# A change to a kernel

A Trainium2 kernel in raw Bass. Each change is traced through the code before it is run; then its result is given, and at the end why.

## The inputs

From the reference program:

~~~python
kernel_name = 'mk_decoder_postln_d2_seqx_r4_1d9c9b'
~~~

The reference program's inputs, by name, type and shape:

~~~text
x: float32 [4, 512, 256]
ctx_1024: float32 [4, 512, 256]
L0_attn_W_in: float32 [256, 256]
L0_attn_b_in: float32 [256]
L0_attn_W_lam: float32 [256, 256]
L0_attn_b_lam: float32 [256]
L0_attn_W_gate: float32 [256, 256]
L0_attn_b_gate: float32 [256]
L0_attn_W_out: float32 [256, 256]
L0_attn_b_out: float32 [256]
L0_attn_gamma: float32 [256]
L0_attn_beta: float32 [256]
L0_xattn_W_ih: float32 [1024, 512]
L0_xattn_W_hh: float32 [1024, 256]
L0_xattn_b_ih: float32 [1024]
L0_xattn_b_hh: float32 [1024]
L0_xattn_Wq: float32 [256, 256]
L0_xattn_Wout: float32 [256, 512]
L0_xattn_b_out: float32 [256]
L0_ffn_router_w: float32 [256, 8]
L0_ffn_router_b: float32 [8]
L0_ffn_we_gate: float32 [8, 256, 256]
L0_ffn_we_up: float32 [8, 256, 256]
L0_ffn_we_down: float32 [8, 256, 256]
L1_attn_x_r: float32 [256]
L1_attn_x_w: float32 [256]
L1_attn_x_k: float32 [256]
L1_attn_x_v: float32 [256]
L1_attn_x_a: float32 [256]
L1_attn_x_g: float32 [256]
L1_attn_k_k: float32 [256]
L1_attn_k_a: float32 [256]
L1_attn_r_k: float32 [16, 16]
L1_attn_W_r: float32 [256, 256]
L1_attn_W_k: float32 [256, 256]
L1_attn_W_v: float32 [256, 256]
L1_attn_W_o: float32 [256, 256]
L1_attn_w_lora_a: float32 [256, 64]
L1_attn_w_lora_b: float32 [64, 256]
L1_attn_w_lora_bias: float32 [256]
L1_attn_a_lora_a: float32 [256, 64]
L1_attn_a_lora_b: float32 [64, 256]
L1_attn_a_lora_bias: float32 [256]
L1_attn_g_lora_a: float32 [256, 128]
L1_attn_g_lora_b: float32 [128, 256]
L1_attn_g_lora_bias: float32 [256]
L1_attn_gn_weight: float32 [256]
L1_attn_gn_bias: float32 [256]
L1_xattn_Wq: float32 [256, 256]
L1_xattn_bq: float32 [256]
L1_xattn_Wk: float32 [256, 256]
L1_xattn_bk: float32 [256]
L1_xattn_Wv: float32 [256, 256]
L1_xattn_bv: float32 [256]
L1_ffn_gate_w: float32 [4, 256]
L1_ffn_eg: float32 [4, 688, 256]
L1_ffn_eu: float32 [4, 688, 256]
L1_ffn_ed: float32 [4, 256, 688]
L1_ffn_sg: float32 [688, 256]
L1_ffn_su: float32 [688, 256]
L1_ffn_sd: float32 [256, 688]
~~~

## The kernel

This version passes the check below. Parts that the changes do not touch are left out, as marked.

~~~python
import math
from contextlib import ExitStack
import numpy as np
import concourse.bass as bass
from concourse import mybir
F32 = mybir.dt.float32
F32R = mybir.dt.float32r
ALU = mybir.AluOpType
ACT = mybir.ActivationFunctionType
AX_X = mybir.AxisListType.X
P = 128
BATCH, SEQ, DIM = 4, 512, 256
KC = DIM // P
TOK = BATCH * SEQ
NB = 512
BLOCKS = TOK // NB
QUARTERS = 4
STRIP = P // QUARTERS
SHIFT = BATCH
LN_EPS = 1e-5
class Scope:
    def __init__(self, nc):
        self.nc = nc
        self.stack = ExitStack()
        self.running = ExitStack()
        self.sems = []
    def __enter__(self):
        return self
    def __exit__(self, *exc):
        self.running.close()
        if self.sems:
            numbers = sorted(x.num for x in self.sems)
            with self.nc.Block() as block:
                @block.sync
                def _(sp):
                    first = numbers[0]
                    for n, after in zip(numbers, [*numbers[1:], None]):
                        if after != n + 1:
                            sp.sem_clear(range(first, n + 1))
                            first = after
        return self.stack.__exit__(*exc)
    def sb(self, name, shape, dtype=F32):
        return self.stack.enter_context(self.nc.sbuf_tensor(name, shape, dtype))
    def ps(self, name, shape):
        return self.stack.enter_context(self.nc.psum_tensor(name, shape, F32))
    def sem(self, name):
        self.sems.append(self.stack.enter_context(self.nc.semaphore(name)))
        return self.sems[-1]
    def block(self):
        return self.running.enter_context(self.nc.Block())
def over_chunks(ap, n=KC):
    return ap.unsqueeze(1).to_broadcast([ap.shape[0], n, ap.shape[1]])
class LayerNorm:
    def __init__(self, s, name, mean_ps, var_ps, width=NB):
        self.mean_ps, self.var_ps = mean_ps, var_ps
        self.d = s.sb(f"{name}_d", [P, KC, width])
        self.sq = s.sb(f"{name}_sq", [P, KC, width])
        self.rstd = s.sb(f"{name}_rstd", [P, width])
        self.y_ready = s.sem(f"{name}_y_ready")
        self.mean_ready = s.sem(f"{name}_mean_ready")
        self.d_ready = s.sem(f"{name}_d_ready")
        self.sq_ready = s.sem(f"{name}_sq_ready")
# ... lines 63 to 86 stand in the diff
        return dve.tensor_tensor(out, self.d[:, :, :], over_chunks(self.rstd[:, :]), ALU.mult)
def recurrence_phase(nc, d, g):
    with Scope(nc) as s:
        w = {m: s.sb(f"rec_w_{m}", [P, KC, DIM]) for m in ("in", "gate", "lam", "out")}
        b = {m: s.sb(f"rec_b_{m}", [P, KC]) for m in ("in", "gate", "lam", "out")}
        gamma = s.sb("rec_gamma", [P, KC])
        beta = s.sb("rec_beta", [P, KC])
        inp = s.sb("rec_inp", [P, KC, NB])
        gate = s.sb("rec_gate", [P, KC, NB])
        lam = s.sb("rec_lam", [P, KC, NB])
        neg_u = s.sb("rec_neg_u", [P, KC, NB])
# ... lines 98 to 109 stand in the diff
        hg_ready = s.sem("rec_hg_ready")
# ... lines 111 to 168 stand in the diff
                dve.memset(lam[:, :, :].rearrange("p k (t b) -> p k t b", b=BATCH)[:, :, :, 0:1], 0.0)\
                   .then_inc(lam_zeroed, 1)
                dve.wait_ge(lam_zeroed, i + 1)
                dve.tensor_tensor_scan(hid[:, :, :].rearrange("p k n -> p (k n)"),
# ... lines 173 to 191 stand in the diff
            pool.memset(g.eps[:, :], LN_EPS).then_inc(g.consts, 1)
            pool.memset(g.spread[:, :, :], 0.0).then_inc(g.consts, 1)
            pool.wait_ge(g.consts, 3)
            for q in range(QUARTERS):
                pool.memset(g.spread[q * STRIP:q * STRIP + 1, q, :], 1.0)
HID = 256
GATES = 4
SRC = 512
SC = SRC // P
QW = HID // QUARTERS
UNROLL = 4
TILES = TOK // P
GATE_W = GATES * HID
XROWS = TOK + UNROLL * BATCH
def quarters(ap):
    return ap.rearrange("p (j c) -> p j c", j=QUARTERS)
def attention_lstm_phase(nc, d, g, next_weights):
    xg_dram = nc.dram_tensor("xg_rows", [XROWS, GATE_W], F32, kind="Internal").ap()
    with Scope(nc) as s:
        w_attn = s.sb("lstm_w_attn", [P, KC, GATE_W])
        w_hid = s.sb("lstm_w_hid", [P, KC, GATE_W])
        w_out_h = s.sb("lstm_w_out_h", [P, KC, DIM])
        keys = s.sb("lstm_keys", [P, KC, TOK])
        values = s.sb("lstm_values", [P, BATCH * SC, DIM])
        ident = s.sb("lstm_ident", [P, P])
        sel_batch = s.sb("lstm_sel_batch", [P, BATCH])
        with Scope(nc) as q:
            w_x = q.sb("lstm_w_x", [P, KC, GATE_W])
            w_q = q.sb("lstm_w_q", [P, KC, HID])
            w_out_c = q.sb("lstm_w_out_c", [P, KC, DIM])
            b_out = q.sb("lstm_b_out", [P, DIM])
            b_x = q.sb("lstm_b_x", [P, GATE_W])
            b_h = q.sb("lstm_b_h", [P, GATE_W])
            x_tile = q.sb("lstm_x_tile", [P, 2, KC, P])
            xg_tile = q.sb("lstm_xg_tile", [P, 2, GATE_W])
            loaded = q.sem("lstm_loaded")
            LOADS = 11
            def load(sp):
                loads = [(w_q[:, :, :], d["lstm_w_q"]), (w_out_c[:, :, :], d["lstm_w_out_c"]),
# ... lines 231 to 237 left out
                for dst, src in loads:
                    sp.dma_start(dst, src).then_inc(loaded, 16)
                assert len(loads) == LOADS
            norm_phase(nc, g, "ln_recurrence", load)
            big_ps = q.ps("lstm_big_ps", [P, 2, NB])
            xg_ps = q.ps("lstm_xg_ps", [P, 2, GATE_W])
# ... lines 244 to 255 left out
            def _(sp):
                sp.wait_ge(bias_sum, 2)
                sp.dma_start(xg_dram[TOK:XROWS, :], b_x[0:XROWS - TOK, :]).then_inc(bias_stored, 16)
                for u in range(2):
                    sp.sem_inc(xg_stored[u], 16)
                with sp.Fori(0, TILES // 2) as i:
                    for u in range(2):
                        sp.wait_ge(xg_read, 2 * i + u + 3)
                        sp.dma_start(xg_dram[bass.ds((2 * i + u) * P, P), :], xg_tile[:, u, :])\
# ... lines 265 to 269 left out
            def _(pe):
                pe.wait_ge(loaded, 16 * LOADS)
                n = 0
                for o in range(KC):
                    for b in range(BATCH):
                        if n >= 2:
                            pe.wait_ge(keys_read, n - 1)
                        for k in range(KC):
                            mm = pe.matmul(big_ps[:, n % 2, :], w_q[:, k, o * P:(o + 1) * P],
                                           g.ctxT[:, k, b * SRC:(b + 1) * SRC], start=(k == 0), stop=(k == KC - 1))
                        mm.then_inc(kv_ready, 1)
                        n += 1
                for c in range(BATCH * SC):
# ... lines 283 to 286 left out
                    for k in range(KC):
                        mm = pe.matmul(big_ps[:, n % 2, 0:DIM], g.ctxT[:, k, c * P:(c + 1) * P], w_out_c[:, k, :],
# ... lines 289 to 292 left out
                pe.sem_inc(xg_ready, 2)
                with pe.Fori(0, TILES // 2) as i:
# ... lines 295 to 310 left out
            def _(pool):
                with pool.Fori(0, TILES // 2) as i:
                    for u in range(2):
                        pool.wait_ge(xg_ready, 2 * i + 2)
                        pool.tensor_copy(x_tile[:, u, :, :], g.xT[:, :, bass.ds(SHIFT + (2 * i + u) * P, P)])\
                            .then_inc(x_copied, 1)
            @block.vector
            def _(dve):
                dve.wait_ge(loaded, 16 * LOADS)
                dve.tensor_tensor(b_x[:, :], b_x[:, :], b_h[:, :], ALU.add).then_inc(bias_sum, 1)
                for w, f in ((w_x, 0.5), (w_attn, 0.5), (w_hid, 0.25)):
                    for k in range(KC):
                        cols = quarters(w[:, k, :])[:, :, 0:3 * QW]
                        dve.tensor_scalar(cols, cols, f, None, ALU.mult)
                for k in range(KC):
                    cols = quarters(w_hid[:, k, :])[:, :, 3 * QW:]
                    dve.tensor_scalar(cols, cols, 0.5, None, ALU.mult)
                dve.tensor_scalar(w_out_h[:, :, :], w_out_h[:, :, :], 0.5, None, ALU.mult).then_inc(scaled, 1)
                dve.wait_ge(bias_sum, 1)
                cols = quarters(b_x[:, :])[:, :, 0:3 * QW]
                dve.tensor_scalar(cols, cols, 0.5, None, ALU.mult).then_inc(bias_sum, 1)
                for c in range(BATCH * SC):
                    n = KC * BATCH + c
                    dve.wait_ge(kv_ready, n + 1)
                    dve.tensor_tensor(values[:, c, :], big_ps[:, n % 2, 0:DIM], b_out[:, :], ALU.add).then_inc(values_read, 1)
                dve.wait_ge(bias_sum, 2)
                dve.sem_inc(xg_read, 2)
                with dve.Fori(0, TILES // 2) as i:
                    for u in range(2):
                        dve.wait_ge(xg_ready, 2 * i + u + 3)
                        dve.wait_ge(xg_stored[u], 16 * (i + 1))
                        dve.tensor_tensor(xg_tile[:, u, :], xg_ps[:, u, :], b_x[:, :], ALU.add).then_inc(xg_read, 1)
        HALF_SRC = SRC // 2
        with Scope(nc) as q:
            xg = q.sb("lstm_xg", [P, UNROLL, GATE_W])
            attn = q.sb("lstm_attn", [P, KC, BATCH])
            hid = q.sb("lstm_hid", [P, KC, STRIP])
# ... lines 348 to 363 left out
            ifg_ps = q.ps("lstm_ifg_ps", [P, NB])[:, 0:3 * QW]
            attn_banks = q.ps("lstm_attn_ps", [P, KC, NB])
            attn_ps = attn_banks[:, :, 0:BATCH]
            score_ps = q.ps("lstm_score_ps", [P, 2, NB])
            alpha_ps = q.ps("lstm_alpha_ps", [P, 2, HALF_SRC])
            out_ps = q.ps("lstm_out_ps", [P, 2, NB])
            o_gate_ps = out_ps[:, 0, DIM:DIM + QW]
# ... lines 371 to 401 left out
            def x_rows(t):
                return xg_dram[bass.ds(t * BATCH, BATCH), :]
            @block.sync
            def _(sp):
# ... lines 406 to 410 left out
                with sp.Fori(0, SEQ // UNROLL) as i:
# ... lines 412 to 418 left out
            def _(pe):
                def rows_of(ps, j):
                    return ps[j * STRIP:j * STRIP + BATCH, :]
# ... lines 422 to 434 left out
                def o_sums(u):
# ... lines 436 to 438 left out
                    for w, col in ((w_hid, hid), (w_attn, attn)):
# ... lines 440 to 444 left out
                def batch_rows(ps, n, b):
                    return ps[b * STRIP:b * STRIP + 1, 0:n]
                def output_part(o, k):
                    pe.matmul(attn_ps[:, o, :], w_out_h[:, k, o * P:(o + 1) * P], hid[:, k, 0:BATCH],
# ... lines 449 to 454 left out
                def context_part(half, n):
                    c = 2 * half + n
                    for b in range(BATCH):
                        mm = pe.matmul(batch_rows(out_ps[:, half, :], DIM, b), alpha[:, c, b:b + 1],
# ... lines 459 to 463 left out
                for k in range(KC):
                    gate_part(0, w_hid, hid, k, False)
                with pe.Fori(0, SEQ // UNROLL) as i:
                    for u in range(UNROLL):
# ... lines 468 to 477 left out
                        for half in range(2):
                            for k in range(KC):
                                for b in range(BATCH):
                                    lo = b * SRC + half * HALF_SRC
                                    mm = pe.matmul(batch_rows(score_ps[:, half, :], HALF_SRC, b), hid[:, k, b:b + 1],
# ... lines 483 to 496 left out
                        gate_part(u + 1, w_hid, hid, 0, False)
# ... lines 498 to 502 left out
                        gate_part(u + 1, w_hid, hid, 1, False)
# ... lines 504 to 507 left out
            def _(act):
                act.wait_ge(zeroed, 1)
                act.activation(tanh_c[:, :], cell[:, GATES, :], ACT.Tanh)
                act.sem_inc(attn_ready, 1)
                with act.Fori(0, SEQ // UNROLL) as i:
                    for u in range(UNROLL):
# ... lines 514 to 521 left out
                        for half in range(2):
                            act.wait_ge(max_ready, 2 * t + half + 1)
                            act.activation(expo[:, half, :], score_ps[:, half, 0:HALF_SRC], ACT.Exp, bias=neg_max[:, half:half + 1],
                                           accum_out=total[:, half:half + 1]).then_inc(exp_ready, 1)
                        act.wait_ge(max_all_ready, t + 1)
                        act.activation(shrink[:, :], neg_max[:, :], ACT.Exp, scale=-1.0, bias=neg_max_all[:, :])\
# ... lines 528 to 532 left out
            def _(dve):
# ... lines 534 to 537 left out
                for ps in (ifg_ps, score_ps[:, :, :], out_ps[:, :, :]):
                    dve.memset(ps, 0.0)
                dve.memset(cell[:, :, :], 0.0)
                dve.memset(hid[:, :, :], 0.0)
                dve.memset(attn[:, :, :], 0.0).then_inc(zeroed, 1)
                with dve.Fori(0, SEQ // UNROLL) as i:
                    for u in range(UNROLL):
                        t = i * UNROLL + u
                        dve.wait_ge(ifg_tanh, t + 1)
                        dve.scalar_tensor_tensor(out=uv[:, :, :], in0=cell[:, 1:3, :], scalar=1.0,
                                                 in1=cell[:, 3:5, :], op0=ALU.add, op1=ALU.mult).then_inc(uv_ready, 1)
                        dve.wait_ge(uv_ready, t + 1)
                        dve.scalar_tensor_tensor(out=cell[:, GATES, :], in0=uv[:, 1, :], scalar=0.5,
                                                 in1=uv[:, 0, :], op0=ALU.mult, op1=ALU.add).then_inc(c_ready, 1)
                        dve.wait_ge(c_tanh, t + 1)
                        dve.wait_ge(o_tanh, t + 1)
                        dve.scalar_tensor_tensor(out=h_row[:, :], in0=cell[:, 0, :], scalar=1.0,
                                                 in1=tanh_c[:, :], op0=ALU.add, op1=ALU.mult).then_inc(h_row_ready, 1)
                        dve.wait_ge(h_row_ready, t + 1)
                        dve.transpose(hid[:, :, :], h_row[:, :].rearrange("p (k c) -> p k c", k=KC)).then_inc(h_ready, 1)
# ... lines 558 to 567 left out
                        dve.tensor_tensor(total_sum[:, :], shrunk[:, 0:1], shrunk[:, 1:2], ALU.add).then_inc(total_ready, 1)
# ... lines 569 to 575 left out
                        dve.tensor_scalar(first_row[:, :], out_ps[:, 0, 0:DIM], factor[:, 0:1], None, ALU.mult)\
# ... lines 577 to 579 left out
                        for k in range(KC):
                            cols = slice(k * P, (k + 1) * P)
                            dve.scalar_tensor_tensor(out=out_row[:, cols], in0=out_ps[:, 1, cols], scalar=factor[:, 1:2],
                                                     in1=first_row[:, cols], op0=ALU.mult, op1=ALU.add).then_inc(out_row_ready, 1)
            @block.gpsimd
            def _(pool):
                pool.memset(xg[:, :, :], 0.0).then_inc(xg_zeroed, 1)
                pool.sem_inc(attn_kept, 1)
                with pool.Fori(0, SEQ // UNROLL) as i:
                    for u in range(UNROLL):
                        t = i * UNROLL + u
                        cols = g.xT[:, :, bass.ds(SHIFT + t * BATCH, BATCH)]
                        pool.wait_ge(attn_ready, t + 2)
                        pool.tensor_tensor(cols, cols, attn[:, :, :], ALU.add).then_inc(attn_kept, 1)
def norm_phase(nc, g, name, load=None, out=None):
    QT = NB // QUARTERS
    with Scope(nc) as s:
        mean_ps = s.ps(f"{name}_mean_ps", [P, BLOCKS, NB])
        var_ps = s.ps(f"{name}_var_ps", [P, 2, NB])[:, :, 0:QT]
        rstd_ps = s.ps(f"{name}_rstd_ps", [P, 2, NB])
        d = s.sb(f"{name}_d", [P, BLOCKS, KC, NB])
        sq = s.sb(f"{name}_sq", [P, BLOCKS, KC, NB])
        rstd = s.sb(f"{name}_rstd", [P, BLOCKS, QT])
        mean_ready = s.sem(f"{name}_mean_ready")
        d_ready = s.sem(f"{name}_d_ready")
        sq_ready = s.sem(f"{name}_sq_ready")
# ... lines 606 to 609 left out
        x_done = s.sem(f"{name}_x_done")
        stored = s.sem(f"{name}_stored")
        block = s.block()
        def x_cols(i):
            return g.xT[:, :, SHIFT + i * NB:SHIFT + (i + 1) * NB]
        @block.sync
        def _(sp):
            if load is not None:
                load(sp)
            if out is not None:
                for i in range(BLOCKS):
                    sp.wait_ge(x_done, i + 1)
                    sp.dma_start(out[:, :, i * NB:(i + 1) * NB], x_cols(i)).then_inc(stored, 16)
                sp.wait_ge(stored, 16 * BLOCKS)
        @block.tensor
        def _(pe):
            def means(i):
                for k in range(KC):
                    mm = pe.matmul(mean_ps[:, i, :], g.mean_mat[:, :], x_cols(i)[:, k, :], start=(k == 0), stop=(k == KC - 1))
                mm.then_inc(mean_ready, 1)
            def variances(i):
                pe.wait_ge(sq_ready, i + 1)
                if i >= 2:
                    pe.wait_ge(std_ready, i - 1)
                for k in range(KC):
                    for q in range(QUARTERS):
                        mm = pe.matmul(var_ps[q * STRIP:(q + 1) * STRIP, i % 2, :], g.mean_mat[:, 0:STRIP],
                                       sq[:, i, k, q * QT:(q + 1) * QT], start=(k == 0), stop=(k == KC - 1))
                mm.then_inc(var_ready, 1)
            def spread_rstd(i):
                pe.wait_ge(rstd_ready, i + 1)
                if i >= 2:
                    pe.wait_ge(x_done, i - 1)
# ... lines 643 to 646 left out
            for i in range(BLOCKS):
                if i + 1 < BLOCKS:
# ... lines 649 to 652 left out
            spread_rstd(BLOCKS - 1)
        @block.scalar
        def _(act):
            def squares(i):
                act.wait_ge(d_ready, i + 1)
                act.activation(sq[:, i, :, :], d[:, i, :, :], ACT.Square).then_inc(sq_ready, 1)
            squares(0)
            for i in range(BLOCKS):
                if i + 1 < BLOCKS:
                    squares(i + 1)
                act.wait_ge(var_ready, i + 1)
                act.activation(rstd[:, i, :], var_ps[:, i % 2, :], ACT.Sqrt, bias=g.eps[:, :]).then_inc(std_ready, 1)
        @block.vector
        def _(dve):
            def deviation(i):
                dve.wait_ge(mean_ready, i + 1)
                dve.tensor_tensor(d[:, i, :, :], x_cols(i), over_chunks(mean_ps[:, i, :]), ALU.subtract).then_inc(d_ready, 1)
            def result(i):
                dve.wait_ge(spread, i + 1)
                dve.tensor_tensor(x_cols(i), d[:, i, :, :], over_chunks(rstd_ps[:, i % 2, :]), ALU.mult).then_inc(x_done, 1)
            deviation(0)
            for i in range(BLOCKS):
                if i + 1 < BLOCKS:
                    deviation(i + 1)
                if i > 0:
                    result(i - 1)
                dve.wait_ge(std_ready, i + 1)
                dve.reciprocal(rstd[:, i, :], rstd[:, i, :]).then_inc(rstd_ready, 1)
            result(BLOCKS - 1)
TOP = 2
TB = NB // P
class Router:
# ... lines 685 to 693 left out
        self.before = s.sb(f"{name}_before", [P, E, E])
# ... lines 695 to 730 left out
    def keep_logits(self, act, n, bias):
        act.wait_ge(self.logit_rows_summed, n + 1)
        act.activation(self.logit_rows[:, :], self.rows_ps, ACT.Identity, bias=bias).then_inc(self.logit_rows_ready, 1)
    def keep_weights(self, act, n):
# ... lines 735 to 737 left out
        act.copy(self.weight_rows[:, bass.ds(n * NB, NB)], self.rows_ps).then_inc(self.weight_rows_ready, 1)
    def vector(self, dve, n):
        E, at = self.n, [0]
        def then(ins):
            at[0] += 1
            ins.then_inc(self.step, 1)
            dve.wait_ge(self.step, n * self.STEPS + at[0])
        def spread(ap):
            return ap.unsqueeze(2).to_broadcast([P, TB, E])
        def own(ap):
            return ap.unsqueeze(3).to_broadcast([P, TB, E, E])
        def other(ap):
            return ap.unsqueeze(2).to_broadcast([P, TB, E, E])
        dve.wait_ge(self.logits_turned, n + 1)
        then(dve.tensor_copy(self.logits[:, :, :], self.cols_ps))
        then(dve.tensor_reduce(self.total[:, :], self.logits[:, :, :], AX_X, ALU.max))
        dve.tensor_tensor(self.expo[:, :, :], self.logits[:, :, :], spread(self.total[:, :]), ALU.subtract)\
           .then_inc(self.shifted, 1)
        dve.wait_ge(self.expo_ready, n + 1)
        if self.softmax_first:
            then(dve.tensor_reduce(self.total[:, :], self.expo[:, :, :], AX_X, ALU.add))
            then(dve.reciprocal(self.total[:, :], self.total[:, :]))
            then(dve.tensor_tensor(self.expo[:, :, :], self.expo[:, :, :], spread(self.total[:, :]), ALU.mult))
        ranked = self.expo[:, :, :] if self.softmax_first else self.logits[:, :, :]
        dve.tensor_tensor(self.above[:, :, :, :], other(ranked), own(ranked), ALU.is_gt)
        then(dve.tensor_tensor(self.same[:, :, :, :], other(ranked), own(ranked), ALU.is_equal))
        then(dve.tensor_tensor(self.same[:, :, :, :], self.same[:, :, :, :],
                               self.before[:, :, :].unsqueeze(1).to_broadcast([P, TB, E, E]), ALU.mult))
        then(dve.tensor_tensor(self.above[:, :, :, :], self.above[:, :, :, :], self.same[:, :, :, :], ALU.add))
        then(dve.tensor_reduce(self.rank[:, :, :], self.above[:, :, :, :], AX_X, ALU.add))
        then(dve.tensor_scalar(self.rank[:, :, :], self.rank[:, :, :], float(TOP), None, ALU.is_lt))
        then(dve.tensor_tensor(self.weights[:, :, :], self.rank[:, :, :], self.expo[:, :, :], ALU.mult))
        then(dve.tensor_reduce(self.total[:, :], self.weights[:, :, :], AX_X, ALU.add))
        if self.softmax_first:
            then(dve.tensor_scalar(self.total[:, :], self.total[:, :], 1e-20, None, ALU.add))
        then(dve.reciprocal(self.total[:, :], self.total[:, :]))
        dve.tensor_tensor(self.weights[:, :, :], self.weights[:, :, :], spread(self.total[:, :]), ALU.mult)\
           .then_inc(self.weights_ready, 1)
        assert at[0] == self.STEPS
# ... lines 777 to 785 left out
class RawWeights:
    LOADS = 4
# ... lines 788 to 791 left out
        self.loaded = [s.sem(f"{x.name}_raw_loaded{n}") for n in range(2)]
    def load(self, sp, ei):
        x, buf, e = self.x, ei % 2, self.x.order[ei]
        for m, name in enumerate(("gate", "up")):
# ... lines 796 to 799 left out
        kept = self.down[:, buf, :].rearrange("p (c n) -> p c n", c=x.chunks)
        sp.dma_start(kept[0:x.rows, 0:x.chunks - 1, :], down[0:full, :].rearrange("(c p) n -> p c n", p=x.rows))\
          .then_inc(self.loaded[buf], 16)
        sp.dma_start(kept[0:x.last_rows, x.chunks - 1, :], down[full:x.inner, :]).then_inc(self.loaded[buf], 16)
def mixture_phase(nc, d, g, x, raw):
    E, IC, INNER = x.routed, x.chunks, x.inner
    PAIRS = BLOCKS // 2
    NP = 2 * IC
    HI, LO = range(2)
    with Scope(nc) as s:
# ... lines 810 to 813 left out
        loaded = s.sem(f"{x.name}_loaded")
        LOADS = 4 if f"{x.name}_b_router" in d else 3
        def load(sp):
# ... lines 817 to 819 left out
            if LOADS == 4:
# ... lines 821 to 829 left out
        gate_ps = s.ps(f"{x.name}_gate_ps", [P, 2, NB])
        up_ps = s.ps(f"{x.name}_up_ps", [P, 2, NB])
        down_ps = s.ps(f"{x.name}_down_ps", [P, KC, NB])
        aux_ps = s.ps(f"{x.name}_aux_ps", [P, 2, NB])
# ... lines 834 to 849 left out
        x_done = s.sem(f"{x.name}_x_done")
# ... lines 851 to 861 left out
        def x_cols(i):
            return g.xT[:, :, bass.ds(SHIFT + i * NB, NB)]
# ... lines 864 to 870 left out
        def _(pe):
            PASSES = ((HI, HI), (HI, LO), (LO, HI))
            pe.wait_ge(loaded, 16 * LOADS)
            for ei, e in enumerate(x.order):
                buf = ei % 2
                def up_and_gate(i, n, gn):
# ... lines 877 to 879 left out
                    for which, ps, ready in ((0, gate_ps, gate_ready), (1, up_ps, up_ready)):
                        for w_part, x_part in PASSES:
                            for k in range(KC):
                                lo = k * INNER + c * x.rows
                                mm = pe.matmul(ps[0:m, n % 2, :], w_gu[:, buf, w_part, which, lo:lo + m],
                                               x_in[:, x_part, k, bass.ds(i * NB, NB)],
# ... lines 886 to 904 left out
                def spread_weights(i, blk):
                    pe.wait_ge(spread_ready, blk + 1)
                    pe.matmul(spread_ps, pick[:, e, :], router.weight_rows[:, bass.ds(i * NB, NB)], start=True, stop=True)\
# ... lines 908 to 937 left out
        def _(act):
            def split_weights(ei):
                buf = ei % 2
                act.wait_ge(raw.loaded[buf], 16 * raw.LOADS * (ei // 2 + 1))
# ... lines 942 to 947 left out
            act.wait_ge(loaded, 16 * LOADS)
            act.wait_ge(zeroed, 1)
            act.sem_inc(spread_ready, 1)
            for ei in range(len(x.order)):
                def keep_spread(i):
                    w_blk = before(ei) * BLOCKS + i
                    act.wait_ge(spread_turned, w_blk + 1)
                    act.wait_ge(down_used, ei * BLOCKS + i + 1)
                    act.copy(spread[:, :], spread_ps).then_inc(spread_ready, 1)
                if ei + 1 < len(x.order):
                    if ei > 0:
                        act.wait_ge(down_used, ei * BLOCKS + 1)
                    split_weights(ei + 1)
                with act.Fori(0, PAIRS) as ii:
                    for u in range(2):
                        i = 2 * ii + u
                        for c in range(IC):
# ... lines 965 to 969 left out
                            act.activation(gu[0:m, n % 2, :], gate_ps[0:m, n % 2, :], ACT.Silu).then_inc(silu_ready, 1)
# ... lines 971 to 979 left out
        def _(dve):
# ... lines 981 to 986 left out
            dve.sem_inc(gu_ready, 2)
            dve.sem_inc(down_used, 1)
            for i in range(BLOCKS):
                dve.tensor_copy(x_in[:, HI, :, i * NB:(i + 1) * NB], g.xT[:, :, SHIFT + i * NB:SHIFT + (i + 1) * NB]).then_inc(x_hi, 1)
            split_weights(0)
            dve.wait_ge(router.filled, 2)
            for ei in range(len(x.order)):
                def add_block(i):
                    blk = ei * BLOCKS + i
                    dve.wait_ge(down_ready, blk + 1)
                    if weighted(ei):
                        w_blk = before(ei) * BLOCKS + i
                        dve.wait_ge(spread_ready, w_blk + 2)
                        dve.wait_ge(x_done, w_blk + 1)
                        dve.tensor_tensor(part[:, :, :], down_ps[:, :, :], over_chunks(spread[:, :]), ALU.mult).then_inc(down_used, 1)
                    else:
                        dve.tensor_tensor(x_cols(i), down_ps[:, :, :], x_cols(i), ALU.add).then_inc(down_used, 1)
# ... lines 1004 to 1025 left out
        def _(pool):
# ... lines 1027 to 1036 left out
            else:
                pool.sem_inc(zeroed, 1)
            router.gpsimd(pool)
            pool.sem_inc(gu_lo, 2)
            pool.sem_inc(x_done, 1)
            for i in range(BLOCKS):
                pool.wait_ge(x_hi, i + 1)
                cols = slice(i * NB, (i + 1) * NB)
                low_part(x_in[:, LO, :, cols], g.xT[:, :, SHIFT + i * NB:SHIFT + (i + 1) * NB], x_in[:, HI, :, cols]).then_inc(x_lo, 1)
            split_weights(0)
            for ei in range(len(x.order)):
                def add_block(i):
                    blk = ei * BLOCKS + i
                    pool.wait_ge(down_used, blk + 2)
                    pool.tensor_tensor(x_cols(i), x_cols(i), part[:, :, :], ALU.add).then_inc(x_done, 1)
# ... lines 1052 to 1066 left out
HEADS, HD = 16, 16
HALF = HD // 2
# ... lines 1069 to 1082 left out
def rwkv_phase(nc, d, g):
    with Scope(nc) as s:
# ... lines 1085 to 1094 left out
        loaded = s.sem("rw_loaded")
        LOADS = 1 + 3 + 3 + 3 + 1 + 8 + 1
# ... lines 1097 to 1125 left out
        gate = s.sb("rw_gate", [P, 2, DIM])
# ... lines 1127 to 1135 left out
        kept = s.sb("rw_kept", [P, HALF, HD])
# ... lines 1137 to 1139 left out
        mean = s.sb("rw_mean", [P, HEADS])
# ... lines 1141 to 1194 left out
        mean_ready = s.sem("rw_mean_ready")
# ... lines 1196 to 1200 left out
        normed = s.sem("rw_normed")
        affine = s.sem("rw_affine")
# ... lines 1203 to 1206 left out
        x_done = s.sem("rw_x_done")
# ... lines 1208 to 1214 left out
        def tokens(c, before=0):
            cols = g.xT[:, :, bass.ds(SHIFT * (1 - before) + c * P, P)]
# ... lines 1217 to 1220 left out
        def _(pe):
# ... lines 1222 to 1229 left out
            def project(m):
                pe.wait_ge(x_copied, m + 1)
                for o_ in range(KC):
                    sums(col_ps[:, o_, :], lambda part, k: w["r"][:, part, k, o_ * P:(o_ + 1) * P], x)
                sums(col_ps[0:LORA, 2, :], lambda part, k: wa["w"][:, part, k, :], x)
                sums(col_ps[0:LORA, 3, :], lambda part, k: wa["a"][:, part, k, :], x).then_inc(cols_ready, 1)
                for ps, name in ((k_ps[:, 0, :], "k"), (k_ps[:, 1, :], "kk"), (rv_ps[:, 0, :], "r"), (rv_ps[:, 1, :], "v")):
                    mm = sums(ps, x, lambda part, k: w[name][:, part, k, :])
                mm.then_inc(rkv_ready, 1)
                pe.wait_ge(inner_ready, m + 1)
                for k in range(KC):
                    mm = pe.matmul(lg_ps[:, 0:P], wa_g[:, k, :], r_col[:, k, :], start=(k == 0), stop=(k == KC - 1))
                mm.then_inc(lg_ready, 1)
                for n, (inner, m_) in enumerate(((lora_w, "w"), (lora_a, "a"))):
                    pe.matmul(wa_ps[:, n, :], first[:, :], rows[:, (W_BIAS, A_BIAS)[n], :], start=True, stop=False)
                    mm = pe.matmul(wa_ps[:, n, :], inner[:, :], wb[m_][:, :], start=False, stop=True)
                mm.then_inc(outer_ready, 1)
                pe.wait_ge(lg_act, m + 1)
                pe.matmul(g_ps[:, 0:DIM], first[:, :], rows[:, G_BIAS, :], start=True, stop=False)
                pe.matmul(g_ps[:, 0:DIM], lora_g[:, :], wb["g"][:, :], start=False, stop=True).then_inc(g_ready, 1)
            def output(c):
                pe.wait_ge(gated_ready, c + 1)
                for k in range(KC):
                    mm = pe.transpose(o_col_ps[:, k, :], gated[:, k * P:(k + 1) * P], ident[:, :])
                mm.then_inc(gated_turned, 1)
                pe.wait_ge(o_col_ready, c + 1)
                for o_ in range(KC):
                    for k in range(KC):
                        mm = pe.matmul(y_ps[:, o_, :], w_o[:, k, o_ * P:(o_ + 1) * P], o_col[:, k, :],
                                       start=(k == 0), stop=(k == KC - 1))
                mm.then_inc(y_ready, 1)
# ... lines 1261 to 1266 left out
            pe.wait_ge(loaded, 16 * LOADS)
# ... lines 1268 to 1273 left out
        def _(act):
# ... lines 1275 to 1277 left out
            def project_products(m):
# ... lines 1279 to 1285 left out
                act.activation(kk_sq[:, :], k_ps[:, 1, :], ACT.Square).then_inc(kk_sq_ready, 1)
# ... lines 1287 to 1289 left out
                act.activation(lora_g[:, :], lg_ps[:, 0:P], ACT.Sigmoid).then_inc(lg_act, 1)
                act.wait_ge(outer_ready, m + 1)
                act.activation(sig[:, :, :], wa_ps[:, :, :], ACT.Sigmoid).then_inc(sig_ready, 1)
# ... lines 1293 to 1297 left out
            def project_gate(m, parity):
                act.wait_ge(g_ready, m + 1)
                act.copy(gate[:, parity, :], g_ps[:, 0:DIM]).then_inc(gate_ready, 1)
            def output_square(c):
                act.wait_ge(o_sum_ready, c + 1)
                act.mul(mean[:, :], mean[:, :], 1.0 / HD).then_inc(mean_ready, 1)
                act.wait_ge(dev_ready, c + 1)
                act.activation(dev_sq[:, :], dev[:, :], ACT.Square).then_inc(dev_sq_ready, 1)
            def output_std(c):
                act.wait_ge(var_ready, c + 1)
                act.activation(var[:, :], var[:, :], ACT.Sqrt, scale=1.0 / HD, bias=g.eps[:, :]).then_inc(std_ready, 1)
# ... lines 1309 to 1333 left out
        def _(pool):
# ... lines 1335 to 1344 left out
            def output_dev(c):
                pool.wait_ge(mean_ready, c + 1)
                pool.tensor_tensor(heads(dev[:, :]), heads(o[:, :]), per_head(mean[:, :]), ALU.subtract).then_inc(dev_ready, 1)
            def output_gate(c, parity):
                pool.wait_ge(std_inverse, c + 1)
                pool.tensor_tensor(heads(dev[:, :]), heads(dev[:, :]), per_head(var[:, :]), ALU.mult).then_inc(normed, 1)
                pool.wait_ge(normed, c + 1)
                steps = ((dev, dev, rows[:, GN_W, :], ALU.mult), (dev, dev, rows[:, GN_B, :], ALU.add),
                         (dev, dev, bonus[:, parity, :], ALU.add), (gated, dev, gate[:, parity, :], ALU.mult))
                for n, (out, a, b, op) in enumerate(steps):
                    ins = pool.tensor_tensor(out[:, :], a[:, :], b, op)
                    if n < len(steps) - 1:
                        ins.then_inc(affine, 1)
                        pool.wait_ge(affine, c * (len(steps) - 1) + n + 1)
                ins.then_inc(gated_ready, 1)
            def project_key(m):
# ... lines 1361 to 1363 left out
                pool.tensor_tensor(k_scale[:, :], k_scale[:, :], less_k_a[:, :], ALU.add).then_inc(k_step, 1)
# ... lines 1365 to 1415 left out
        def _(dve):
# ... lines 1417 to 1419 left out
            def project(t, m, parity):
                if t == 6:
                    dve.wait_ge(kk_sq_ready, m + 1)
                    dve.tensor_reduce(kk_norm[:, :], heads(kk_sq[:, :]), AX_X, ALU.add).then_inc(kk_sum_ready, 1)
                elif t == 7:
                    dve.wait_ge(kk_sum_ready, m + 1)
                    dve.tensor_scalar(kk_norm[:, :], kk_norm[:, :], 1e-24, None, ALU.max).then_inc(kk_floored, 1)
                elif t == 9:
                    dve.wait_ge(rv_ready, m + 1)
                    turn_blocks(parity, RECV)
                elif t == 10:
                    dve.wait_ge(kk_norm_ready, m + 1)
                    dve.reciprocal(kk_norm[:, :], kk_norm[:, :]).then_inc(kk_inverse, 1)
                elif t == 11:
                    rows_of = q[:, VALUE, :].rearrange("p (h f i) -> p i f h", f=2, i=HALF)
                    dve.transpose(sc_value[:, parity, :, :].rearrange("p i (f h) -> p i f h", f=2), rows_of)
                elif t == 12:
                    dve.wait_ge(key_ready, m + 1)
                    turn_blocks(parity, KEY).then_inc(kv_turned, 1)
                elif t == 13:
                    dve.wait_ge(rk_ready, 2 * m + 2)
                    dve.tensor_reduce(rk_sum[:, :], heads(rk[:, :]), AX_X, ALU.add).then_inc(rk_summed, 1)
                elif t == 15:
                    dve.wait_ge(decay_ready, m + 1)
                    turn_blocks(parity, DECAY)
                elif t == 17:
                    dve.wait_ge(b_in_ready, m + 1)
                    turn_blocks(parity, UNIT_KEY)
                elif t == 18:
                    turn_blocks(parity, B_IN).then_inc(q_turned, 1)
            def output(t, c):
                if t in (1, 7):
                    part = 0 if t == 1 else 1
                    dve.wait_ge(o_folded, 2 * c + part + 1)
                    steps = slice(part * STEPS // 2, (part + 1) * STEPS // 2)
                    dve.tensor_reduce(o_scan[:, :, steps].rearrange("p i t -> p t i"), o_terms[:, steps, :, 0:HD // 4], AX_X, ALU.add)\
                       .then_inc(o_summed, 1)
                elif t == 8:
                    dve.wait_ge(o_summed, 2 * c + 2)
                    dve.transpose(o[:, :].rearrange("p (h f i) -> p i f h", f=2, i=HALF),
                                  o_scan[:, :, :].rearrange("p i (f h) -> p i f h", f=2)).then_inc(o_turned, 1)
                elif t == 9:
                    dve.wait_ge(o_turned, c + 1)
                    dve.tensor_reduce(mean[:, :], heads(o[:, :]), AX_X, ALU.add).then_inc(o_sum_ready, 1)
                elif t == 14:
                    dve.wait_ge(dev_sq_ready, c + 1)
                    dve.tensor_reduce(var[:, :], heads(dev_sq[:, :]), AX_X, ALU.add).then_inc(var_ready, 1)
                elif t == 17:
                    dve.wait_ge(std_ready, c + 1)
                    dve.reciprocal(var[:, :], var[:, :]).then_inc(std_inverse, 1)
                elif t == 31:
                    dve.wait_ge(y_ready, c + 1)
                    x = tokens(c)
                    dve.tensor_tensor(x, x, by_batch(y_ps[:, :, :]), ALU.add).then_inc(x_done, 1)
            def tile(c, parity, has_next, has_last):
                dve.wait_ge(q_turned, c + 1)
                dve.wait_ge(vk_ready, c + 1)
                for t in range(STEPS):
# ... lines 1478 to 1487 left out
                    dve.tensor_reduce(sa[:, :], sa_terms[:, :, :], AX_X, ALU.add).then_inc(sa_ready, 1)
# ... lines 1489 to 1496 left out
                    dve.tensor_tensor(state[:, parity, t + 1, :, :], kept[:, :, :], sab[:, :, :], ALU.subtract).then_inc(state_ready, 1)
            dve.wait_ge(loaded, 16 * LOADS)
# ... lines 1499 to 1502 left out
            dve.tensor_scalar(less_k_a[:, :], rows[:, K_A, :], -1.0, 1.0, ALU.mult, ALU.add).then_inc(w_step, 1)
# ... lines 1504 to 1520 left out
def cross_attention_phase(nc, d, g, next_weights):
    with Scope(nc) as s:
# ... lines 1523 to 1535 left out
        loaded = s.sem("ca_loaded")
        LOADS = 8
        def load(sp):
            sp.dma_start(ctx_all[:, :, :], d["ctxT"]).then_inc(loaded, 16)
# ... lines 1540 to 1547 left out
        out_ps = s.ps("ca_out_ps", [P, KC, SEQ])
# ... lines 1549 to 1563 left out
        x_done = s.sem("ca_x_done")
# ... lines 1565 to 1573 left out
        def _(pool):
            pool.wait_ge(loaded, 16 * LOADS)
            with pool.Fori(0, BATCH) as i:
                pool.wait_ge(x_done, i + 1)
# ... lines 1578 to 1580 left out
        def _(pe):
            pe.wait_ge(loaded, 16 * LOADS)
# ... lines 1583 to 1622 left out
        def _(act):
            act.wait_ge(loaded, 16 * LOADS)
            with act.Fori(0, BATCH) as i:
                for n, (m, dst) in enumerate((("q", q), ("k", k_))):
                    for o in range(KC):
                        act.wait_ge(qk_ready, 4 * i + 2 * n + o + 1)
                        act.activation(dst[:, o, :], qk_ps[:, o, :], ACT.Identity, bias=b[m][:, o:o + 1]).then_inc(qk_kept, 1)
# ... lines 1630 to 1643 left out
        def _(dve):
            dve.wait_ge(loaded, 16 * LOADS)
            dve.sem_inc(x_done, 1)
            with dve.Fori(0, BATCH) as i:
# ... lines 1648 to 1658 left out
                ins.then_inc(x_done, 1)
# ... lines 1660 to 1663 left out
def decoder_program(nc, d):
    with Scope(nc) as s:
        g = Shared()
        g.xT = s.sb("xT", [P, KC, SHIFT + TOK])
        g.mean_mat = s.sb("mean_mat", [P, P])
        g.spread = s.sb("spread", [P, QUARTERS, P])
        g.eps = s.sb("eps", [P, 1])
        g.consts = s.sem("consts")
# ... lines 1672 to 1674 left out
                g.ctxT = c.sb("ctxT", [P, KC, BATCH * SRC])
# ... lines 1676 to 1759 left out
~~~

## The check

Each version is built for the chip and then run in the instruction-level simulator with its race detector on. The run must end, and the outputs must be finite and agree with the reference within bounds. A version can fail by a data race, a semaphore race, a deadlock, NaN or inf, wrong values, a read of memory that it has not written, or a refusal by the build. The simulator fills memory that was never written with NaN and refuses most reads of bytes that still belong to an earlier tile.

## Change 1, to the kernel above

~~~diff
--- before.py
+++ after.py
@@ -63,24 +63,27 @@
         self.var_ready = s.sem(f"{name}_var_ready")
         self.std_ready = s.sem(f"{name}_std_ready")
         self.rstd_ready = s.sem(f"{name}_rstd_ready")
-    def tensor(self, pe, n, y, ones):
+    def mean(self, pe, n, y, ones):
         pe.wait_ge(self.y_ready, n + 1)
         for k in range(KC):
             mm = pe.matmul(self.mean_ps, ones, y(k), start=(k == 0), stop=(k == KC - 1))
         mm.then_inc(self.mean_ready, 1)
+    def deviation(self, dve, n, y):
+        dve.wait_ge(self.mean_ready, n + 1)
+        dve.tensor_tensor(self.d[:, :, :], y, over_chunks(self.mean_ps), ALU.subtract)\
+           .then_inc(self.d_ready, 1)
+    def squares(self, act, n):
+        act.wait_ge(self.d_ready, n + 1)
+        act.activation(self.sq[:, :, :], self.d[:, :, :], ACT.Square).then_inc(self.sq_ready, 1)
+    def variance(self, pe, n, ones):
         pe.wait_ge(self.sq_ready, n + 1)
         for k in range(KC):
             mm = pe.matmul(self.var_ps, ones, self.sq[:, k, :], start=(k == 0), stop=(k == KC - 1))
         mm.then_inc(self.var_ready, 1)
-    def scalar(self, act, n, eps):
-        act.wait_ge(self.d_ready, n + 1)
-        act.activation(self.sq[:, :, :], self.d[:, :, :], ACT.Square).then_inc(self.sq_ready, 1)
+    def root(self, act, n, eps):
         act.wait_ge(self.var_ready, n + 1)
         act.activation(self.rstd[:, :], self.var_ps, ACT.Sqrt, bias=eps).then_inc(self.std_ready, 1)
-    def vector(self, dve, n, y, out):
-        dve.wait_ge(self.mean_ready, n + 1)
-        dve.tensor_tensor(self.d[:, :, :], y, over_chunks(self.mean_ps), ALU.subtract)\
-           .then_inc(self.d_ready, 1)
+    def result(self, dve, n, out):
         dve.wait_ge(self.std_ready, n + 1)
         dve.reciprocal(self.rstd[:, :], self.rstd[:, :]).then_inc(self.rstd_ready, 1)
         dve.wait_ge(self.rstd_ready, n + 1)
@@ -98,12 +101,16 @@
         hid = s.sb("rec_hid", [P, KC, NB])
         hn = s.sb("rec_hn", [P, KC, NB])
         hg = s.sb("rec_hg", [P, KC, NB])
-        proj_ps = {m: s.ps(f"rec_ps_{m}", [P, KC, NB]) for m in ("in", "gate", "lam")}
+        in_lam_ps = s.ps("rec_in_lam_ps", [P, KC, NB])
+        gate_ps = s.ps("rec_gate_ps", [P, KC, NB])
         stat_ps = s.ps("rec_stat_ps", [P, 2, NB])
-        out_ps = proj_ps["in"]
+        out_ps = s.ps("rec_out_ps", [P, KC, NB])
+        x_loaded = s.sem("rec_x_loaded")
+        more_x_loaded = s.sem("rec_more_x_loaded")
+        ctx_loaded = s.sem("rec_ctx_loaded")
         loaded = s.sem("rec_loaded")
-        proj = s.sem("rec_proj")
-        act_done = s.sem("rec_act_done")
+        proj_ready = {m: s.sem(f"rec_{m}_ready") for m in ("in", "gate", "lam")}
+        kept = {m: s.sem(f"rec_{m}_kept") for m in ("in", "gate", "lam")}
         neg_u_done = s.sem("rec_neg_u_done")
         lam_zeroed = s.sem("rec_lam_zeroed")
         affine = s.sem("rec_affine")
@@ -111,58 +118,87 @@
         out_ready = s.sem("rec_out_ready")
         x_done = s.sem("rec_x_done")
         ln_h = LayerNorm(s, "rec_lnh", stat_ps[:, 0, :], stat_ps[:, 1, :])
-        LOADS = 12
+        LOADS = 10
         block = s.block()
+        def x_cols(i):
+            return bass.ds(SHIFT + i * NB, NB)
         @block.sync
         def _(sp):
-            sp.dma_start(g.xT[:, :, SHIFT:], d["xT"]).then_inc(loaded, 16)
-            sp.dma_start(g.ctxT[:, :, :], d["ctxT"]).then_inc(loaded, 16)
-            for m in ("in", "gate", "lam", "out"):
-                sp.dma_start(w[m][:, :, :], d[f"rec_w_{m}"]).then_inc(loaded, 16)
-                sp.dma_start(b[m][:, :], d[f"rec_b_{m}"]).then_inc(loaded, 16)
-            sp.dma_start(gamma[:, :], d["rec_gamma"]).then_inc(loaded, 16)
-            sp.dma_start(beta[:, :], d["rec_beta"]).then_inc(loaded, 16)
+            sp.dma_start(g.xT[:, :, x_cols(0)], d["xT"][:, :, 0:NB]).then_inc(x_loaded, 16)
+            sp.dma_start(g.xT[:, :, SHIFT + NB:], d["xT"][:, :, NB:]).then_inc(more_x_loaded, 16)
+            sp.dma_start(g.ctxT[:, :, :], d["ctxT"]).then_inc(ctx_loaded, 16)
+            sp.wait_ge(ctx_loaded, 16)
         @block.tensor
         def _(pe):
-            pe.wait_ge(loaded, 16 * LOADS)
-            pe.wait_ge(g.consts, 1)
-            with pe.Fori(0, BLOCKS) as i:
-                x_cols = bass.ds(SHIFT + i * NB, NB)
-                pe.wait_ge(x_done, i + 1)
-                for m in ("in", "gate", "lam"):
-                    for o in range(KC):
-                        for k in range(KC):
-                            mm = pe.matmul(proj_ps[m][:, o, :], w[m][:, k, o * P:(o + 1) * P],
-                                           g.xT[:, k, x_cols], start=(k == 0), stop=(k == KC - 1))
-                    mm.then_inc(proj, 1)
-                ln_h.tensor(pe, i, lambda k: hid[:, k, :], g.mean_mat[:, :])
+            def project(i, m):
+                ps = gate_ps if m == "gate" else in_lam_ps
+                for o in range(KC):
+                    for k in range(KC):
+                        mm = pe.matmul(ps[:, o, :], w[m][:, k, o * P:(o + 1) * P], g.xT[:, k, x_cols(i)],
+                                       start=(k == 0), stop=(k == KC - 1))
+                mm.then_inc(proj_ready[m], 1)
+            def output(i):
                 pe.wait_ge(hg_ready, i + 1)
                 for o in range(KC):
                     for k in range(KC):
                         mm = pe.matmul(out_ps[:, o, :], w["out"][:, k, o * P:(o + 1) * P], hg[:, k, :],
                                        start=(k == 0), stop=(k == KC - 1))
                 mm.then_inc(out_ready, 1)
+            def hid_chunk(k):
+                return hid[:, k, :]
+            pe.wait_ge(loaded, 16 * LOADS)
+            pe.wait_ge(x_loaded, 16)
+            project(0, "in")
+            project(0, "gate")
+            pe.wait_ge(kept["in"], 1)
+            project(0, "lam")
+            pe.wait_ge(g.consts, 1)
+            pe.wait_ge(more_x_loaded, 16)
+            with pe.Fori(0, BLOCKS - 1) as i:
+                pe.wait_ge(kept["lam"], i + 1)
+                project(i + 1, "in")
+                ln_h.mean(pe, i, hid_chunk, g.mean_mat[:, :])
+                pe.wait_ge(kept["gate"], i + 1)
+                project(i + 1, "gate")
+                ln_h.variance(pe, i, g.mean_mat[:, :])
+                pe.wait_ge(kept["in"], i + 2)
+                project(i + 1, "lam")
+                output(i)
+            ln_h.mean(pe, BLOCKS - 1, hid_chunk, g.mean_mat[:, :])
+            ln_h.variance(pe, BLOCKS - 1, g.mean_mat[:, :])
+            output(BLOCKS - 1)
         @block.scalar
         def _(act):
+            def keep(i, m, dst, ps, f):
+                act.wait_ge(proj_ready[m], i + 1)
+                for o in range(KC):
+                    a = act.activation(dst[:, o, :], ps[:, o, :], f, bias=b[m][:, o:o + 1])
+                a.then_inc(kept[m], 1)
+            for m in ("in", "gate", "lam", "out"):
+                act.dma_start(w[m][:, :, :], d[f"rec_w_{m}"]).then_inc(loaded, 16)
+                act.dma_start(b[m][:, :], d[f"rec_b_{m}"]).then_inc(loaded, 16)
+            act.dma_start(gamma[:, :], d["rec_gamma"]).then_inc(loaded, 16)
+            act.dma_start(beta[:, :], d["rec_beta"]).then_inc(loaded, 16)
             act.wait_ge(loaded, 16 * LOADS)
             act.wait_ge(g.consts, 2)
-            with act.Fori(0, BLOCKS) as i:
-                act.wait_ge(x_done, i + 1)
-                for n, (m, dst, f) in enumerate((("in", inp, ACT.Silu), ("gate", gate, ACT.Silu),
-                                                 ("lam", lam, ACT.Sigmoid))):
-                    act.wait_ge(proj, 3 * i + n + 1)
-                    for o in range(KC):
-                        a = act.activation(dst[:, o, :], proj_ps[m][:, o, :], f, bias=b[m][:, o:o + 1])
-                    a.then_inc(act_done, 1)
-                ln_h.scalar(act, i, g.eps[:, :])
+            keep(0, "in", inp, in_lam_ps, ACT.Silu)
+            keep(0, "gate", gate, gate_ps, ACT.Silu)
+            keep(0, "lam", lam, in_lam_ps, ACT.Sigmoid)
+            with act.Fori(0, BLOCKS - 1) as i:
+                act.wait_ge(neg_u_done, i + 1)
+                keep(i + 1, "in", inp, in_lam_ps, ACT.Silu)
+                ln_h.squares(act, i)
+                ln_h.root(act, i, g.eps[:, :])
+                keep(i + 1, "lam", lam, in_lam_ps, ACT.Sigmoid)
+                act.wait_ge(hg_ready, i + 1)
+                keep(i + 1, "gate", gate, gate_ps, ACT.Silu)
+            ln_h.squares(act, BLOCKS - 1)
+            ln_h.root(act, BLOCKS - 1, g.eps[:, :])
         @block.vector
         def _(dve):
-            dve.wait_ge(loaded, 16 * LOADS)
-            dve.memset(g.xT[:, :, 0:SHIFT], 0.0)
-            dve.sem_inc(x_done, 1)
-            with dve.Fori(0, BLOCKS) as i:
-                x_cols = bass.ds(SHIFT + i * NB, NB)
-                dve.wait_ge(act_done, 3 * i + 3)
+            def recurrence(i):
+                dve.wait_ge(kept["in"], i + 1)
+                dve.wait_ge(kept["lam"], i + 1)
                 dve.scalar_tensor_tensor(out=neg_u[:, :, :], in0=lam[:, :, :], scalar=1.0, in1=inp[:, :, :],
                                          op0=ALU.subtract, op1=ALU.mult).then_inc(neg_u_done, 1)
                 dve.wait_ge(neg_u_done, i + 1)
@@ -173,19 +209,33 @@
                                        lam[:, :, :].rearrange("p k n -> p (k n)"),
                                        neg_u[:, :, :].rearrange("p k n -> p (k n)"),
                                        0.0, ALU.mult, ALU.subtract).then_inc(ln_h.y_ready, 1)
-                ln_h.vector(dve, i, hid[:, :, :], hn[:, :, :]).then_inc(affine, 1)
+            def normed(i):
+                ln_h.deviation(dve, i, hid[:, :, :])
+                ln_h.result(dve, i, hn[:, :, :]).then_inc(affine, 1)
                 dve.wait_ge(affine, 2 * i + 1)
                 for o in range(KC):
                     a = dve.tensor_scalar(hn[:, o, :], hn[:, o, :], gamma[:, o:o + 1], beta[:, o:o + 1],
                                           ALU.mult, ALU.add)
                 a.then_inc(affine, 1)
                 dve.wait_ge(affine, 2 * i + 2)
+                dve.wait_ge(kept["gate"], i + 1)
                 dve.tensor_tensor(hg[:, :, :], hn[:, :, :], gate[:, :, :], ALU.mult).then_inc(hg_ready, 1)
+            def add_output(i):
                 dve.wait_ge(out_ready, i + 1)
                 for o in range(KC):
-                    a = dve.scalar_tensor_tensor(out=g.xT[:, o, x_cols], in0=out_ps[:, o, :], scalar=b["out"][:, o:o + 1],
-                                                 in1=g.xT[:, o, x_cols], op0=ALU.add, op1=ALU.add)
+                    cols = g.xT[:, o, x_cols(i)]
+                    a = dve.scalar_tensor_tensor(out=cols, in0=out_ps[:, o, :], scalar=b["out"][:, o:o + 1],
+                                                 in1=cols, op0=ALU.add, op1=ALU.add)
                 a.then_inc(x_done, 1)
+            dve.memset(g.xT[:, :, 0:SHIFT], 0.0)
+            dve.wait_ge(loaded, 16 * LOADS)
+            recurrence(0)
+            with dve.Fori(0, BLOCKS - 1) as i:
+                normed(i)
+                recurrence(i + 1)
+                add_output(i)
+            normed(BLOCKS - 1)
+            add_output(BLOCKS - 1)
         @block.gpsimd
         def _(pool):
             pool.memset(g.mean_mat[:, :], 1.0 / DIM).then_inc(g.consts, 1)
~~~

### Trace

1. The diff, in order.
   - `LayerNorm`: `tensor`, `scalar` and `vector` become `mean`, `deviation`, `squares`, `variance`, `root` and `result`. They keep the same buffers and semaphores.
   - Allocation: `proj_ps` (three two-bank tensors) becomes `in_lam_ps` and `gate_ps`, and `out_ps` gets its own tensor. New semaphores are `x_loaded`, `more_x_loaded`, `ctx_loaded`, `proj_ready[m]` and `kept[m]`; `proj` and `act_done` go. `LOADS` goes from 12 to 10.
   - Sync: xT is loaded in two pieces, then ctxT. The weight loads move to the scalar queue.
   - Tensor, scalar and vector: blocks are software-pipelined, with block 0's projections and recurrence ahead of the loop, `Fori(0, BLOCKS - 1)` in the middle, and the last normalisation after it. Waits on `x_done` disappear.

2. Space. PSUM holds `in_lam_ps` [P, 2, 512] fp32 (2 banks), `gate_ps` (2), `stat_ps` (2) and `out_ps` (2), which is 8 of 8 banks. The old total was 6 + 2 = 8. No SBUF tensor is added.

3. Loads. The scalar queue issues four weights, four biases, gamma and beta, so 10 DMAs, and `16 * LOADS` = 160 is the full total. The Trainium skill's DMA page says that only the full increment means all data landed, and that partial counts on a shared semaphore mislead. Every wait on `loaded` is for 160, so this holds. The x pieces and ctx each have their own semaphore and a wait of 16. The pieces cover columns 4 to 515 and 516 onward, with sources 0:512 and 512:, which match.

4. Who waits for x? PE waits `x_loaded` before `project(0, "in")`, and `more_x_loaded` before the loop, whose first x read is block 1. DVE reads xT only in `add_output(i)`, after `out_ready >= i + 1`. PE signals that after passing both x waits, so DVE inherits them. The DVE memset of columns 0:4 now runs before any load wait, but touches no byte of either DMA.
   ctxT is waited on by SP before the block ends, so the next phase finds it landed.

5. `in_lam_ps` is shared by two projections. Does a matmul overwrite a bank ACT is still reading? The sequence is in(0), wait `kept["in"] >= 1`, lam(0). In trip i, `kept["lam"] >= i + 1` precedes in(i+1), and `kept["in"] >= i + 2` precedes lam(i+1). Trip 0 waits 1 and 2; trip 2 waits 3 and 4. `kept` is incremented on the second activation of each pair, and the skill's PSUM page calls the ScalarE queue strict FIFO, so the first one is covered. `gate_ps`: `kept["gate"] >= i + 1` precedes gate(i+1).

6. `stat_ps`. Bank 0 is rewritten by mean(i+1). DVE read it in `deviation(i)`, whose `d_ready` leads to ACT `squares(i)` and to `sq_ready`, which PE awaited in `variance(i)`. Bank 1 is rewritten by variance(i+1). ACT read it in `root(i)`, then `std_ready`, then DVE `result(i)`, then `hg_ready`, awaited by PE in `output(i)`. Both sit before the new writes on PE.

7. `out_ps` loses the `x_done` wait. Can output(i+1) write while DVE still reads in `add_output(i)`? PE waits `hg_ready >= i + 2`. That increment belongs to `normed(i + 1)`, which follows `add_output(i)` on DVE: within the loop for i = 0 and 1, and from trip 2 to `normed(3)` after it. The VectorE queue is strict FIFO, and between them stand waits on `affine`, fed by DVE instructions issued later than the read. The order closes through `hg_ready`.

8. SBUF buffers written ahead by ACT.
   - `inp`: `keep(i + 1, "in")` follows `wait_ge(neg_u_done, i + 1)`, and only the `neg_u` instruction reads `inp`.
   - `lam`: it is read by `neg_u`, zeroed in part, then read by the scan, which increments `y_ready`. ACT writes lam(i+1) after `root(i)`, which awaited `var_ready`; PE reached that after waiting `y_ready >= i + 1` in `mean(i)`. Ordered transitively.
   - `gate`: written after `hg_ready >= i + 1`, which is the reader's own increment.
   - `sq`: squares(i+1) comes after `var_ready >= i + 1` in `root(i)`.
   - `rstd`: root(i+1) comes after `hg_ready >= i + 1`, later than the multiply that read `rstd`. For `root(3)` the loop's last wait is 3, which covers `result(2)`.

9. SBUF buffers written by DVE.
   - `hid`: scan(i+1) follows `normed(i)`, which waited `mean_ready >= i + 1`, so PE had finished reading `hid`; the deviation read is earlier on the same engine, with `std_ready` waits after it.
   - `d`: deviation(i+1) follows `std_ready >= i + 1`, after ACT's squares(i).
   - `hg`: hg(i+1) follows `out_ready >= i + 1` in `add_output(i)`, when PE has read it.
   - `neg_u`: rewritten after its scan, with `mean_ready` between, itself behind `y_ready`.

10. Does the crossed order deadlock? Trip 0: PE gets `kept["lam"]` 1 from ACT's prologue, runs in(1), and mean(0) takes `y_ready` 1 from recurrence(0). It passes `kept["gate"]` 1, runs gate(1), and waits `sq_ready` 1. ACT passes `neg_u_done` 1, keeps in(1), then squares after `d_ready` 1. PE runs variance(0); ACT roots; PE passes `kept["in"]` 2 and runs lam(1), which ACT keeps. DVE finishes `normed(0)` with `kept["gate"]` 1, giving `hg_ready` 1, which releases ACT's gate(1) and PE's output(0). DVE recurrence(1) needs `kept["in"]` and `kept["lam"]` at 2, both granted; add_output(0) needs `out_ready` 1.
    Trip 1 begins with `kept["lam"]` 2, and its gate wait of 2 is met by ACT's end of trip 0. Trip 2 projects block 3. The tail needs `y_ready` 4 (recurrence(3) in trip 2), `kept["gate"]` 4, `hg_ready` 4 and `out_ready` 4. All are supplied.

11. Counts. `affine` rises by 2 per block, awaited at 2i+1 and 2i+2. `lam_zeroed` and `neg_u_done` rise by 1 per block. Each new `kept` and `proj_ready` has one incrementing engine, so no wait can be met by a different source. `x_done` is now only incremented; no wait depends on it. `g.consts`: PE waits 1 before its first use of `mean_mat`; ACT waits 2 before `eps`.

12. Values: each block's formulas, weights and start/stop flags are unchanged, and the scan begins from 0.0 in each block, so pipelining carries nothing between blocks. Projections of block i+1 read x columns that `add_output(i)` does not touch. Whether omitted lines still call the removed `LayerNorm` methods is not shown; the printed `norm_phase` does not use the class.

13. The riskiest new access is PE's write of `out_ps` in output(i+1) without an `x_done` wait; its wait for `hg_ready >= i + 2` closes it, since the DVE increment follows `add_output(i)`. No fault was found, and the forecast is a pass.

Verdict before the run: it passes the check (chance of passing: 90 in 100).

### Result

The version passed the check.

## Why change 1 passed

A near version failed with a semaphore race:

~~~text
SemaphoreRace: PE (I-62) waits for semaphore $103 rec_x_loaded >= 16, which can be met by SP (I-52) (incremented it to 16) and also by SP (I-55) (incremented it to 64): on hardware the wait may pass after either.
~~~

From that version to this one:

~~~diff
--- before.py
+++ after.py
@@ -107,4 +107,5 @@
         out_ps = s.ps("rec_out_ps", [P, KC, NB])
         x_loaded = s.sem("rec_x_loaded")
+        more_x_loaded = s.sem("rec_more_x_loaded")
         ctx_loaded = s.sem("rec_ctx_loaded")
         loaded = s.sem("rec_loaded")
@@ -124,6 +125,6 @@
         @block.sync
         def _(sp):
-            for i in range(BLOCKS):
-                sp.dma_start(g.xT[:, :, x_cols(i)], d["xT"][:, :, i * NB:(i + 1) * NB]).then_inc(x_loaded, 16)
+            sp.dma_start(g.xT[:, :, x_cols(0)], d["xT"][:, :, 0:NB]).then_inc(x_loaded, 16)
+            sp.dma_start(g.xT[:, :, SHIFT + NB:], d["xT"][:, :, NB:]).then_inc(more_x_loaded, 16)
             sp.dma_start(g.ctxT[:, :, :], d["ctxT"]).then_inc(ctx_loaded, 16)
             sp.wait_ge(ctx_loaded, 16)
@@ -153,6 +154,6 @@
             project(0, "lam")
             pe.wait_ge(g.consts, 1)
+            pe.wait_ge(more_x_loaded, 16)
             with pe.Fori(0, BLOCKS - 1) as i:
-                pe.wait_ge(x_loaded, 16 * (i + 2))
                 pe.wait_ge(kept["lam"], i + 1)
                 project(i + 1, "in")
~~~

The easiest place to break was the split x load. PE may start `project(0, "in")` when block 0's columns have landed, while later columns are still in flight. Here `x_loaded` gets one increment of 16, from the DMA of columns `0:NB`, and PE waits for 16. The rest goes to `more_x_loaded`, also one DMA, with `pe.wait_ge(more_x_loaded, 16)` ahead of the loop that first reads block 1. Each value has one source.

The near version put four DMAs on `x_loaded`, with no wait between their issues. The message says the wait for 16 can be met by I-52, which brings the semaphore to 16, and by I-55, which brings it to 64. So 16 does not say which load landed. Its loop waits, `16 * (i + 2)`, are 32, 48 and 64; the message does not name them, and 64 is the full total.

The deciding rule is in the message and in the Trainium skill's DMA page: two DMAs in flight on one semaphore can fill each other's count, and only the full total means landed. The ten loads on `loaded` stay safe because every wait on it is for 160, the full total.

The pipelined buffers pass through `kept`, `hg_ready` and `out_ready`; for example, output(i+1) needs `hg_ready >= i + 2`, which DVE issues after `add_output(i)`.

The trace in hindsight. The forecast was right. Steps 3 and 4 decided it: a semaphore with a wait of 16 for each x piece, 160 for the ten shared loads, and `more_x_loaded` ahead of the first read of block 1. Step 11's reason, one incrementing engine, would not by itself exclude the near version's fault, where SP alone issued all four DMAs; steps 3 and 4 carry that point. Step 12 says openly that uses of the removed `LayerNorm` methods in omitted lines are unseen; the pass settles that for the build. The result also agrees with the deadlock trace of step 10 and the PSUM total of 8 banks in step 2. A run on a chip: not run.

To carry over. When a load is split so that work can start on the first piece, check that each wait's value is reachable from only one set of DMAs: a semaphore per separately awaited piece, a wait for the full total, or every later load on that semaphore issued only after the wait or after the counted loads have landed.
